# Macaron block: two top-2 expert FFNs around a linear recurrent unit

A Trainium2 kernel in raw Bass, and a series of changes to it. Each change is traced through the code, then its result is given.

The kernel keeps four sequences of 1024 tokens in `xres` and runs them through an expert feed-forward, a linear recurrence and a second expert feed-forward. In each feed-forward pass, normalised rows are scattered by indirect DMA into per-expert regions of `rows_dram`, then `expert_tiles` works through 39 tiles of 256 rows, some unrolled and some in a `Fori` loop. For each tile the sync queue loads `xt`, the tensor engine transposes and multiplies split fp16 operands into PSUM, the scalar and vector engines build the gated activation, and the pool queue scatters `yout` to `y_dram`. Each token's two expert outputs are then loaded into `yin` and added to `xres`. All order between engines and DMAs comes from hand-written semaphore counts, and `link` makes the vector engine wait for its own earlier instruction.

## The inputs

The reference program's inputs, by name, type and shape:

~~~text
L0_attn_inputs: float32 [4, 1024, 128]
L0_attn_nu_log: float32 [128]
L0_attn_theta_log: float32 [128]
L0_attn_B_re: float32 [128, 128]
L0_attn_B_im: float32 [128, 128]
L0_attn_C_re: float32 [128, 128]
L0_attn_C_im: float32 [128, 128]
L0_attn_D: float32 [128]
L0_attn_gamma_log: float32 [128]
L0_ffn_router_w: float32 [8, 128]
L0_ffn_router_b: float32 [8]
L0_ffn_w1: float32 [8, 1024, 128]
L0_ffn_b1: float32 [8, 1024]
L0_ffn_w2: float32 [8, 128, 512]
L0_ffn_b2: float32 [8, 128]
~~~

## The kernel

This version passes the check below. Parts that the changes do not touch are left out, as marked.

~~~python
from contextlib import ExitStack
import concourse.bass as bass
from concourse import mybir
FP32 = mybir.dt.float32
FP16 = mybir.dt.float16
I32 = mybir.dt.int32
ACT = mybir.ActivationFunctionType
ALU = mybir.AluOpType
AX = mybir.AxisListType.X
P = 128
BATCH, SEQ = 4, 1024
TOK = BATCH * SEQ
GT = SEQ // P
NE, HID, TOPK = 8, 512, 2
HB = HID // P
SLOT = 256
NTILE = TOPK * TOK // SLOT + NE - 1
REG = TOK + SLOT
ROWW = P + 2
WS = 16.0
OUTSIDE = 1 << 20
BIG = 3.0e38
TWO_PI = 6.283185307179586
PI = 3.14159274
LOG2_E, LN2_HIGH, LN2_LOW = 1.4426950408889634, 0.693359375, -2.12194440e-4
TWO_PI_PARTS = (6.28125, 0.0019350051879882812, 3.0199159819e-7)
EPS = 1e-5
BUFS = 2
STEP = 4
PEEL = 6
H0, H1 = 1, 1 + (NTILE - PEEL) // STEP
REST = PEEL + (H1 - H0) * STEP
HALF = SEQ // 2
CHUNK = 4
NC = SEQ // CHUNK
CQ = GT // CHUNK
TURNS = SEQ.bit_length() - 1
def macaron_block(nc, x, nu_log, theta_log, b_re, b_im, c_re_t, c_im_t, d_vec, gamma_log,
                  router_t, router_b, w1_t, b1_t, w2_t, b2, out):
    ctx = ExitStack()
    with ctx:
        def sb(name, shape, dt=FP32):
            return ctx.enter_context(nc.sbuf_tensor(name, shape, dt))
        def sem(name):
            return ctx.enter_context(nc.semaphore(name))
        rows_dram = [nc.dram_tensor(f"rows{f}", [NE * REG + SLOT, ROWW], FP32, kind="Internal").ap() for f in range(2)]
        y_dram = [nc.dram_tensor(f"y{f}", [TOPK * TOK, P], FP32, kind="Internal").ap() for f in range(2)]
        xres = sb("xres", [P, BATCH, GT, P])
        yin = sb("yin", [P, 2, TOPK, GT, P])
        xn = sb("xn", [P, 2, GT, P])
        xnt = sb("xnt", [P, 3, SEQ])
        rows = sb("rows", [P, TOPK, BATCH, GT, ROWW])
        bn = sb("bn", [P, GT, 6])
        mv = sb("mv", [P, 2, GT, 2])
# ... lines 55 to 57 left out
        shift = sb("shift", [P, 2, GT])
        ident = sb("ident", [P, P])
        ident16 = sb("ident16", [P, P], FP16)
        before = sb("before", [P, P], FP16)
        ones16 = sb("ones16", [P, P], FP16)
        w1h = sb("w1h", [P, NE * 2 * HID], FP16)
        w1l = sb("w1l", [P, NE * 2 * HID], FP16)
        w2h = sb("w2h", [P, NE * HB * P], FP16)
        w2l = sb("w2l", [P, NE * HB * P], FP16)
        wst = sb("wst", [P, 2, 2 * HID + HB * P])
        b1g = sb("b1g", [P, NE, 2 * HB])
        bias = sb("bias", [P, STEP, 2 * HB])
        b2p = sb("b2p", [2, NE * P], FP16)
        rwt = sb("rwt", [P, NE])
        rbb = sb("rbb", [P, NE])
        rev_i = sb("rev_i", [P, 2 * NE + NTILE], I32)
        rev_f = sb("rev_f", [P, 2 * NE + NTILE])
        dest_i = sb("dest_i", [P, TOPK, BATCH, GT], I32)
        lg = sb("lg", [P, GT, NE])
        m1 = sb("m1", [P, GT])
        m2 = sb("m2", [P, GT])
        rr = sb("rr", [P, GT])
        oh1 = sb("oh1", [P, GT, NE])
        oh2 = sb("oh2", [P, GT, NE])
        tmp8 = sb("tmp8", [P, GT, NE])
        oh = sb("oh", [P, 2, GT, NE], FP16)
        seen = sb("seen", [P, 2, BATCH + 1, NE], FP16)
        seen1 = sb("seen1", [P, NE])
        dif = sb("dif", [P, 2, GT])
        edif = sb("edif", [P, 2, GT])
        den = sb("den", [P, GT])
        wk = sb("wk", [P, TOPK, GT])
        slotf = sb("slotf", [P, GT, NE])
        slot1 = sb("slot1", [P, GT])
# ... lines 92 to 120 left out
        trig = sb("trig", [P, 8, TURNS])
        turns_i = sb("turns_i", [P, TURNS], I32)
        ex = sb("ex", [P, 3, 4])
        ex_i = sb("ex_i", [P, 2, 4], I32)
        radius = sb("radius", [P, 3])
        power = sb("power", [P, 4, CHUNK])
        ctab = sb("ctab", [P, NC])
        stab = sb("stab", [P, NC])
        states = sb("states", [P, 2, 2, NC + 1])
        b2b = yin[0:2, 0, :, :, :].rearrange("p k t d -> p k (t d)")
        b2h = yin[0:2, 1, :, :, :].rearrange("p k t d -> p k (t d)").bitcast(FP16)
        ge_hi, ge_lo = [b[:, :, :].rearrange("p j s -> p (j s)")[:, 0:NTILE * NE].rearrange("p (t e) -> p t e", e=NE)
                        for b in (gate, act)]
        gate_flat, act_flat = [b[:, :, :].rearrange("p j s -> p (j s)") for b in (gate, act)]
        rot = [gate_flat[:, i * NC:(i + 1) * NC] for i in range(4)]
        yre, yim = [act_flat[:, i * NC:(i + 1) * NC] for i in range(2)]
        scaled = [b[:, i * P:(i + 1) * P] for b in (gate_flat, act_flat) for i in range(2 * HID // P)]
        acth = sb("acth", [P, BUFS, HB, SLOT], FP16)
        actl = sb("actl", [P, BUFS, HB, SLOT], FP16)
        bank = [ctx.enter_context(nc.psum_tensor(f"bank{i}", [P, 512], FP32)) for i in range(8)]
        up_ps, y_ps, t_ps = bank[0:4], bank[4:6], bank[6:8]
        rows16 = rows[:, :, :, :, 0:P].bitcast(FP16)
        xt16 = xt[:, :, :, 0:P].bitcast(FP16)
        logit_ps, rank_ps = bank[2], bank[3]
        t16 = [t[:, :].bitcast(FP16) for t in t_ps]
        s_xin = [sem(f"s_xin{g}") for g in range(BATCH)]
        s_small = sem("s_small")
# ... lines 148 to 152 left out
        s_wh = sem("s_wh")
        s_wl = sem("s_wl")
        s_b1u = sem("s_b1u")
        s_rstd = sem("s_rstd")
        s_xn = sem("s_xn")
        s_tr = sem("s_tr")
        s_xnt = sem("s_xnt")
        s_hi = sem("s_hi")
        s_low = sem("s_low")
        s_ypair = sem("s_ypair")
        s_logit = sem("s_logit")
        s_lg = sem("s_lg")
        s_dif = sem("s_dif")
        s_edif = sem("s_edif")
        s_oh = sem("s_oh")
        s_rank = sem("s_rank")
        s_slot = sem("s_slot")
        s_sent = sem("s_sent")
        s_cnt = sem("s_cnt")
# ... lines 172 to 182 left out
        s_acth = [sem(f"s_acth{i}") for i in range(2)]
        s_actl = [sem(f"s_actl{i}") for i in range(2)]
        s_down = sem("s_down")
        s_yout = sem("s_yout")
        s_ygo = sem("s_ygo")
        s_xgo = sem("s_xgo")
        s_ysent = [sem(f"s_ysent{i}") for i in range(STEP)]
        s_yin = [[sem(f"s_yin{i}_{k}") for k in range(TOPK)] for i in range(2)]
        s_x1 = sem("s_x1")
        s_x1_pool = sem("s_x1_pool")
        s_row = sem("s_row")
        s_bpow = sem("s_bpow")
        s_btr = sem("s_btr")
        s_bt = sem("s_bt")
        s_bu = sem("s_bu")
        s_bud = sem("s_bud")
        s_prod = sem("s_prod")
        s_cx = sem("s_cx")
        s_x2 = sem("s_x2")
        s_x3 = sem("s_x3")
        s_out = sem("s_out")
        order = [("ffn", 0, g) for g in range(BATCH)]
        order += [("lru", 0, 0), ("lru", 0, 1)]
        for g in range(BATCH):
            order += [("ffn", 1, g)] + ([("lru", 0, g + 2)] if g + 2 < BATCH else [])
        number = {inst: n for n, inst in enumerate(order)}
        def xnt_of(n):
            kind, f, g = order[n]
            return g % 2 if kind == "lru" else 2
        def sent_before(f, tile):
            count = lambda n: (n - tile % STEP + STEP - 1) // STEP
            return f * count(NTILE) + count(tile)
        def added(n):
            if 0 < n < BATCH:
                return s_x1_pool, n
            return s_x1, 1 if n == 0 else n - BATCH + 2
        def wait(eng, semaphore, value):
            if not (isinstance(value, int) and value <= 0):
                eng.wait_ge(semaphore, value)
        def expert_tiles(eng, f, tile):
            def peeled(t):
                tile(t, t, lambda u: f * NTILE + t + u, lambda u, each: each * sent_before(f, t + u))
            for t in range(PEEL):
                peeled(t)
            with eng.Fori(H0, H1) as h:
                made = {}
                def value(step, const):
                    if (step, const) not in made:
                        made[step, const] = eng.snap(h * step + const)
                    return made[step, const]
                for t in range(PEEL, PEEL + STEP):
                    tile(t, value(STEP, t - STEP), lambda u: value(STEP, f * NTILE + t + u - STEP),
                         lambda u, each: value(each, each * (sent_before(f, t + u) - 1)))
            for t in range(REST, NTILE):
                peeled(t)
        block = ctx.enter_context(nc.Block())
        @block.sync
        def _(sp):
            small = [(rwt[:, :], router_t), (rbb[:, :], router_b.partition_broadcast(P)),
                     (b1g[:, :, :], b1_t), (b2b[:, 0, :], b2.partition_broadcast(2)),
                     (b_pow[:, 0, 0, :], b_re), (b_pow[:, 1, 0, :], b_im), (c_pow[:, 0, 0, :], c_re_t), (c_pow[:, 1, 0, :], c_im_t),
                     (vec[:, 0:1], nu_log), (vec[:, 1:2], theta_log), (vec[:, 3:4], d_vec), (vec[:, 2:3], gamma_log)]
            for g in range(BATCH):
                for c in range(2):
                    ts = slice(c * GT // 2, (c + 1) * GT // 2)
                    sp.dma_start(xres[:, g, ts, :], x[g].rearrange("(p t) d -> p t d", p=P)[:, ts, :])\
                        .then_inc(s_xin[g], 16)
                if g == 0:
                    for dst, src in small:
                        sp.dma_start(dst, src).then_inc(s_small, 16)
            for e in range(NE):
                if e >= 2:
                    sp.wait_ge(s_wl, 2 * (e - 1))
                sp.dma_start(wst[:, e % 2, 0:2 * HID], w1_t[:, e, :]).then_inc(s_w[e % 2], 16)
                sp.dma_start(wst[:, e % 2, 2 * HID:], w2_t[:, e, :]).then_inc(s_w[e % 2], 16)
            for f in range(2):
                sp.wait_ge(s_tab, f + 1)
                for e in range(NE):
                    row0 = sp.value_load(pad_i[0:1, f, e:e + 1], min_val=0, max_val=NE * REG - SLOT)
                    sp.dma_start(rows_dram[f][bass.ds(row0, SLOT), :].rearrange("(p r) w -> p r w", r=2),
                                 padrow[:, :, :]).then_inc(s_pad, 16)
                sp.dma_start(rows_dram[f][NE * REG:NE * REG + SLOT, :].rearrange("(p r) w -> p r w", r=2),
                             padrow[:, :, :]).then_inc(s_pad, 16)
                def load(t, s, n, dma):
                    row0 = sp.value_load(toff_i[0:1, f, bass.ds(s, 1)], min_val=0, max_val=NE * REG)
                    if t == 0:
                        sp.wait_ge(s_pad, 16 * (NE + 1) * (f + 1))
                        sp.wait_ge(s_sent, 16 * TOPK * BATCH * GT * (f + 1))
                    wait(sp, s_t, n(1 - STEP))
                    wait(sp, s_dest, n(1 - STEP))
                    sp.dma_start(xt[:, t % STEP, :, :],
                                 rows_dram[f][bass.ds(row0, SLOT), :].rearrange("(p r) w -> p r w", r=2))\
                        .then_inc(s_xt[t % STEP], 16)
                    expert = sp.value_load(tex_i[0:1, f, bass.ds(s, 1)], min_val=0, max_val=NE - 1)
                    wait(sp, s_act[HB - 1], n(1 - STEP))
                    sp.dma_start(bias[:, t % STEP, :].unsqueeze(1), b1g[:, bass.ds(expert, 1), :])\
                        .then_inc(s_bias[t % STEP], 16)
                sp.wait_ge(s_b1u, 1)
                expert_tiles(sp, f, load)
                for t in range(NTILE - STEP, NTILE):
                    sp.wait_ge(s_ysent[t % STEP], 32 * (sent_before(f, t) + 1))
                for g in range(BATCH):
                    n = f * BATCH + g
                    if n >= 2:
                        sp.wait_ge(*added(n - 2))
                    for k in range(TOPK):
                        sp.dma_start(yin[:, n % 2, k, :, :],
                                     y_dram[f].rearrange("(k b p t) d -> k b p t d", k=TOPK, b=BATCH, p=P)[k, g])\
                            .then_inc(s_yin[n % 2][k], 16)
            for g in range(BATCH):
                sp.wait_ge(*added(BATCH + g))
                sp.dma_start(out[g].rearrange("(p t) d -> p t d", p=P), xres[:, g, :, :]).then_inc(s_out, 16)
            sp.wait_ge(s_out, 16 * BATCH)
        @block.gpsimd
        def _(pool):
            pool.memset(ident[:, :], 0.0).then_inc(s_pool, 1)
            pool.memset(before[:, :], 1.0).then_inc(s_pool, 1)
            pool.iota(rev_i[:, 0:NE], pattern=[[-1, NE]], base=NE, channel_multiplier=0).then_inc(s_pool, 1)
            pool.iota(rev_i[:, NE:2 * NE], pattern=[[REG, NE]], base=0, channel_multiplier=0).then_inc(s_pool, 1)
            pool.iota(rev_i[:, 2 * NE:], pattern=[[1, NTILE]], base=0, channel_multiplier=0).then_inc(s_pool, 1)
            pool.iota(dest_i[:, :, :, :], pattern=[[TOK, TOPK], [SEQ, BATCH], [1, GT]], base=0,
                      channel_multiplier=GT).then_inc(s_pool, 1)
            pool.wait_ge(s_pool, 2)
            pool.affine_select(out=ident[:, :], in_=ident[:, :], compare_op=ALU.not_equal, fill=1.0, base=0,
                               pattern=[[-1, P]], channel_multiplier=1).then_inc(s_pool, 1)
            pool.affine_select(out=before[:, :], in_=before[:, :], compare_op=ALU.is_gt, fill=0.0, base=0,
                               pattern=[[1, P]], channel_multiplier=-1).then_inc(s_pool, 1)
            pool.memset(ones16[:, :], 1.0).then_inc(s_pool, 1)
            for m in range(TURNS):
                ins = pool.memset(double[:, m:m + 1], float(1 << m))
            ins.then_inc(s_pool, 1)
            def send_rows(f, g):
                pool.wait_ge(s_slot, f * BATCH + g + 1)
                for k in range(TOPK):
                    if k > 0:
                        pool.wait_ge(s_row, f * BATCH + g + 1)
                    for t in range(GT):
                        pool.indirect_dma_start(
                            out=rows_dram[f], out_offset=bass.IndirectOffsetOnAxis(ap=slot_i[:, k, f, g, t:t + 1], axis=0),
                            in_=rows[:, k, g, t, :], in_offset=None).then_inc(s_sent, 16)
            last_row = pool.to_reg(TOPK * TOK - 1)
            def take_meta(t, n, dma):
                pool.wait_ge(s_xt[t % STEP], dma(STEP, 16))
                wait(pool, s_ysent[t % STEP], dma(0, 32))
                pool.sem_inc(s_xgo, 1)
                pool.tensor_copy(dest[:, t % STEP, :], xt[:, t % STEP, :, P])
                pool.tensor_copy(weight[:, t % STEP, :], xt[:, t % STEP, :, P + 1]).then_inc(s_dest, 1)
            def send_y(f, t, n):
                pool.wait_ge(s_yout, n(1))
                pool.sem_inc(s_ygo, 1)
                for r in range(2):
                    pool.indirect_dma_start(
                        out=y_dram[f],
                        out_offset=bass.IndirectOffsetOnAxis(ap=dest[:, t % STEP, r:r + 1], axis=0),
                        in_=yout[:, t % STEP, r, :], in_offset=None, bounds_check=last_row,
                        oob_is_err=False).then_inc(s_ysent[t % STEP], 16)
            def pair_outputs(f, g):
                n = f * BATCH + g
                for k in range(TOPK):
                    pool.wait_ge(s_yin[n % 2][k], 16 * (n // 2 + 1))
                pool.tensor_tensor(yin[:, n % 2, 0, :, :], yin[:, n % 2, 0, :, :], yin[:, n % 2, 1, :, :],
                                   ALU.add).then_inc(s_ypair, 1)
            def add_outputs(f, g):
                n = f * BATCH + g
                pool.wait_ge(s_ypair, n + 1)
                pool.tensor_tensor(xres[:, g, :, :], xres[:, g, :, :], yin[:, n % 2, 0, :, :], ALU.add)\
                    .then_inc(s_x1_pool, 1)
            for f in range(2):
                for g in range(BATCH):
                    send_rows(f, g)
                take_meta(0, lambda u: f * NTILE + u, lambda u, each: each * sent_before(f, u))
                def tile(t, s, n, dma):
                    if t + 1 < NTILE:
                        take_meta(t + 1, lambda u: n(u + 1), lambda u, each: dma(u + 1, each))
                    send_y(f, t, n)
                expert_tiles(pool, f, tile)
                for g in range(BATCH if f == 0 else 0):
                    pair_outputs(f, g)
                    if g > 0:
                        add_outputs(f, g)
        @block.scalar
        def _(act_e):
            def normalise(n):
                kind, f, g = order[n]
                act_e.wait_ge(s_rstd, n + 1)
                if n >= 2:
                    act_e.wait_ge(s_tr, 2 * (n - 1))
                    kind2, f2, g2 = order[n - 2]
                    if kind2 == "ffn":
                        act_e.wait_ge(s_low, f2 * BATCH + g2 + 1)
                for t in range(GT):
                    ins = nc.scalar.activation(xn[:, n % 2, t, :], xres[:, g, t, :], ACT.Identity,
                                               scale=rstd[:, n % 2, t:t + 1], bias=shift[:, n % 2, t:t + 1])
                    if t % 4 == 3:
                        ins.then_inc(s_xn, 1)
            def transposed(n):
                kind, f, g = order[n]
                if kind == "ffn" and f * BATCH + g > 0:
                    act_e.wait_ge(s_logit, f * BATCH + g)
                if kind == "lru" and g >= 2:
# ... lines 383 to 386 left out
            def high_part(f, g):
                n = number["ffn", f, g]
                act_e.wait_ge(s_xn, 2 * n + 2)
                if f > 0:
                    act_e.wait_ge(s_sent, 16 * TOPK * BATCH * GT)
                nc.scalar.copy(rows16[:, 0, g, :, 0:P], xn[:, n % 2, :, :]).then_inc(s_hi, 1)
            def rows_of(f, g):
# ... lines 394 to 396 left out
            def table_for(function, n):
                nc.scalar.activation(unused[:, n:n + 1], ones8[:, 0:1], function)
            def second_row(f, g):
                act_e.wait_ge(s_low, f * BATCH + g + 1)
                nc.scalar.copy(rows16[:, 1, g, :, :], rows16[:, 0, g, :, :]).then_inc(s_row, 1)
# ... lines 402 to 412 left out
            for g in range(BATCH):
# ... lines 414 to 417 left out
                for e in (2 * g, 2 * g + 1):
                    weight_high(e)
            nc.scalar.mul(b2b[:, 1, :], b2b[:, 0, :], WS * WS).then_inc(s_b2, 1)
            act_e.wait_ge(s_b2, 1)
            nc.scalar.copy(b2h[:, 0, 0:NE * P], b2b[:, 1, :]).then_inc(s_b2, 1)
            act_e.wait_ge(s_b2, 2)
            nc.scalar.mul(b2h[:, 1, 0:NE * P], b2h[:, 0, 0:NE * P], ident[0:2, 0:1]).then_inc(s_b2, 1)
            def gates(t, j, n):
                act_e.wait_ge(s_up[j], n(1))
# ... lines 427 to 452 left out
            for f in range(2):
# ... lines 454 to 472 left out
                expert_tiles(act_e, f, tile)
                t = NTILE - 1
                weighted(t, lambda u: f * NTILE + t + u, lambda u, each: each * sent_before(f, t + u))
        @block.vector
        def _(dve):
            count = [0]
            def link(ins):
                count[0] += 1
                ins.then_inc(s_chain, 1)
                dve.wait_ge(s_chain, count[0])
            V = nc.vector
            def over_e(a):
                return a.unsqueeze(2).to_broadcast([P, GT, NE])
            def over_t(a):
                return a.unsqueeze(1).to_broadcast([P, GT, NE])
            V.memset(ones8[:, :], 1.0).then_inc(s_ones, 1)
            V.memset(seen[:, :, 0, :], 0.0)
            link(V.memset(padrow[:, :, :], 0.0))
            link(V.memset(padrow[:, :, P:P + 1], float(OUTSIDE)))
            dve.wait_ge(s_pool, 9)
            V.tensor_copy(ident16[:, :], ident[:, :]).then_inc(s_const, 1)
            link(V.tensor_copy(rev_f[:, :], rev_i[:, :]))
            for k in range(TOPK):
                for g in range(BATCH):
                    ins = V.tensor_copy(rows[:, k, g, :, P:P + 1],
                                        dest_i[:, k, g, :].unsqueeze(2))
            link(ins)
            def measure(n):
                kind, f, g = order[n]
                for t in range(GT):
                    ins = V.bn_stats(bn[:, t, :], xres[:, g, t, :])
                link(ins)
                for t in range(GT):
# ... lines 506 to 523 left out
            def statistics(n):
                measure(n)
                scales(n, 1)
# ... lines 527 to 552 left out
            def weights_and_slots(f, g):
                q = f * BATCH + g
                dve.wait_ge(s_edif, q + 1)
                link(V.tensor_scalar(den[:, :], edif[:, q % 2, :], 1.0, 2.0 * WS * WS, ALU.add, ALU.mult))
                link(V.reciprocal(wk[:, 0, :], den[:, :]))
                link(V.tensor_tensor(wk[:, 1, :], wk[:, 0, :], edif[:, q % 2, :], ALU.mult))
                for k in range(TOPK):
                    link(V.tensor_copy(rows[:, k, g, :, P + 1:P + 2], wk[:, k, :].unsqueeze(2)))
                dve.wait_ge(s_rank, q + 1)
                link(V.tensor_tensor(slotf[:, :, :], rank_ps[:, 0:GT * NE].rearrange("p (t e) -> p t e", e=NE),
                                     over_t(rev_f[:, NE:2 * NE]), ALU.add))
                for k, o in enumerate((oh1, oh2)):
                    link(V.tensor_tensor(tmp8[:, :, :], slotf[:, :, :], o[:, :, :], ALU.mult))
                    link(V.tensor_reduce(slot1[:, :], tmp8[:, :, :], AX, ALU.add))
                    ins = V.tensor_copy(slot_i[:, k, f, g, :], slot1[:, :])
                    if k == 0:
                        link(ins)
                ins.then_inc(s_slot, 1)
            def tile_table(f):
                dve.wait_ge(s_cnt, f + 1)
                link(V.tensor_copy(cnt[:, :], rank_ps[:, 128:128 + NE]))
                link(V.tensor_scalar(cnt_i[:, :], cnt[:, :], float(SLOT - 1), None, ALU.add))
                link(V.tensor_scalar(cnt_i[:, :], cnt_i[:, :], SLOT.bit_length() - 1, None, ALU.logical_shift_right))
                link(V.tensor_copy(ntile[:, :], cnt_i[:, :]))
                link(V.tensor_tensor_scan(upto[:, :], ones8[:, :], ntile[:, :], 0.0, ALU.mult, ALU.add))
                link(V.tensor_tensor(pad_i[:, f, :], cnt[:, :], rev_f[:, NE:2 * NE], ALU.add))
                tiles = rev_f[:, 2 * NE:]
                def grid(a):
                    return a.unsqueeze(1).to_broadcast([P, NTILE, NE])
                link(V.tensor_tensor(ge_hi[:, :, :], tiles.unsqueeze(2).to_broadcast([P, NTILE, NE]),
                                     grid(upto[:, :]), ALU.is_ge))
                link(V.tensor_reduce(tex[:, :], ge_hi[:, :, :], AX, ALU.add))
                link(V.tensor_tensor(ntile[:, :], upto[:, :], ntile[:, :], ALU.subtract))
                link(V.tensor_tensor(ge_lo[:, :, :], tiles.unsqueeze(2).to_broadcast([P, NTILE, NE]),
                                     grid(ntile[:, :]), ALU.is_ge))
                link(V.tensor_tensor(ge_lo[:, :, :], ge_lo[:, :, :], ge_hi[:, :, :], ALU.subtract))
                link(V.scalar_tensor_tensor(base8[:, :], ntile[:, :], -float(SLOT), rev_f[:, NE:2 * NE],
                                            ALU.mult, ALU.add))
                link(V.tensor_tensor(ge_lo[:, :, :], ge_lo[:, :, :], grid(base8[:, :]), ALU.mult))
                link(V.tensor_reduce(toff[:, :], ge_lo[:, :, :], AX, ALU.add))
                link(V.scalar_tensor_tensor(toff[:, :], tiles, float(SLOT), toff[:, :], ALU.mult, ALU.add))
                unused = ge_hi[:, :, NE - 1]
                link(V.scalar_tensor_tensor(ge_lo[:, :, 0], tiles, -float(SLOT), unused, ALU.mult, ALU.mult))
                link(V.scalar_tensor_tensor(ge_lo[:, :, 0], unused, float(NE * REG), ge_lo[:, :, 0],
                                            ALU.mult, ALU.add))
                link(V.tensor_tensor(toff_i[:, f, :], toff[:, :], ge_lo[:, :, 0], ALU.add))
                V.tensor_scalar(tex_i[:, f, :], tex[:, :], float(NE - 1), None, ALU.min).then_inc(s_tab, 1)
                dve.wait_ge(s_tab, f + 1)
            def weight_low(e):
                for i, (hi, lo, a, b) in enumerate(((w1h, w1l, 0, 2 * HID), (w2h, w2l, 2 * HID, 2 * HID + HB * P))):
                    w = b - a
                    dve.wait_ge(s_wh, 2 * e + i + 1)
                    V.scalar_tensor_tensor(lo[:, e * w:(e + 1) * w], wst[:, e % 2, a:b], WS, hi[:, e * w:(e + 1) * w],
                                           ALU.mult, ALU.subtract).then_inc(s_wl, 1)
# ... lines 607 to 627 left out
            def magnitudes():
                exponential(lam[:, 0:3], vec[:, 0:3], 3)
                link(V.tensor_scalar(lam[:, 0:1], lam[:, 0:1], -1.0, None, ALU.mult))
                exponential(radius[:, 0:1], lam[:, 0:1], 1)
                link(V.tensor_tensor(radius[:, 1:2], radius[:, 0:1], radius[:, 0:1], ALU.mult))
                link(V.tensor_tensor(radius[:, 2:3], radius[:, 1:2], radius[:, 1:2], ALU.mult))
                V.tensor_scalar(diag_d[:, :], ident[:, :], vec[:, 3:4], None, ALU.mult)
                for i in range(2):
                    V.tensor_scalar(b_pow[:, i, 0, :], b_pow[:, i, 0, :], lam[:, 2:3], None, ALU.mult)
                V.memset(states[:, :, :, 0:1], 0.0)
                link(V.tensor_scalar(c_pow[:, 1, 0, :], c_pow[:, 1, 0, :], -1.0, None, ALU.mult))
            def turns_of_angle():
                dve.wait_ge(s_pool, 10)
                link(V.tensor_scalar(angle, double[:, :], lam[:, 1:2], None, ALU.mult))
                link(V.tensor_scalar(turns_i[:, :], angle, 1.0 / TWO_PI, None, ALU.mult))
                link(V.tensor_copy(turns, turns_i[:, :]))
                for part in TWO_PI_PARTS:
                    link(V.scalar_tensor_tensor(angle, turns, -part, angle, ALU.mult, ALU.add))
                link(V.tensor_scalar(half, angle, 0.5, None, ALU.mult))
                link(V.tensor_tensor(square, half, half, ALU.mult))
                by_power, factorial = ([1.0], [1.0]), 1.0
                for i in range(2, 18):
                    factorial *= i
                    by_power[(i + 1) % 2].insert(0, (-1.0 if (i // 2) % 2 else 1.0) / factorial)
                of_sine, of_cosine = by_power
                pair = ((sine, of_sine), (cosine, of_cosine))
                for acc, c in pair:
                    ins = V.tensor_scalar(acc, square, c[0], None, ALU.mult)
                link(ins)
                for i in range(1, len(of_sine) - 1):
                    for acc, c in pair:
                        ins = V.scalar_tensor_tensor(acc, acc, c[i], square, ALU.add, ALU.mult)
                    link(ins)
                for acc, c in pair:
                    ins = V.tensor_scalar(acc, acc, c[-1], None, ALU.add)
                link(ins)
                link(V.tensor_tensor(sine, sine, half, ALU.mult))
                V.scalar_tensor_tensor(s_all, sine, 2.0, cosine, ALU.mult, ALU.mult)
                link(V.scalar_tensor_tensor(c_all, sine, -2.0, sine, ALU.mult, ALU.mult))
                link(V.tensor_scalar(c_all, c_all, 1.0, None, ALU.add))
                link(V.tensor_tensor(turns, c_all, c_all, ALU.mult))
                link(V.tensor_tensor(square, s_all, s_all, ALU.mult))
                link(V.tensor_tensor(square, square, turns, ALU.add))
                link(V.tensor_scalar(square, square, -0.5, 1.5, ALU.mult, ALU.add))
                V.tensor_tensor(c_all, c_all, square, ALU.mult)
                link(V.tensor_tensor(s_all, s_all, square, ALU.mult))
# ... lines 674 to 701 left out
                    c_n, s_n = c_all[:, a:a + 1], s_all[:, a:a + 1]
                    V.tensor_scalar(rot[0][:, 0:n], stab[:, 0:n], s_n, None, ALU.mult)
                    link(V.tensor_scalar(rot[1][:, 0:n], ctab[:, 0:n], s_n, None, ALU.mult))
                    V.scalar_tensor_tensor(ctab[:, n:2 * n], ctab[:, 0:n], c_n, rot[0][:, 0:n],
                                           ALU.mult, ALU.subtract)
                    link(V.scalar_tensor_tensor(stab[:, n:2 * n], stab[:, 0:n], c_n, rot[1][:, 0:n],
                                                ALU.mult, ALU.add))
            def add_outputs(f, g):
                n = f * BATCH + g
                if f == 0 and g > 0:
                    dve.wait_ge(*added(n))
                    return
                dve.wait_ge(s_ypair, n + 1)
                V.tensor_tensor(xres[:, g, :, :], xres[:, g, :, :], yin[:, n % 2, 0, :, :], ALU.add).then_inc(s_x1, 1)
                dve.wait_ge(*added(n))
            def recurrence(g):
                dve.wait_ge(s_bu, g + 1)
                w_re, w_im = [ps[:, 0:NC].rearrange("n (q p) -> n p q", q=CQ) for ps in up_ps[0:2]]
                by_chunk = lambda a: a.rearrange("n (p q) -> n p q", q=CQ)
                V.tensor_tensor(by_chunk(rot[0]), by_chunk(ctab[:, :]), w_re, ALU.mult)
                V.tensor_tensor(by_chunk(rot[1]), by_chunk(stab[:, :]), w_im, ALU.mult)
                V.tensor_tensor(by_chunk(rot[2]), by_chunk(ctab[:, :]), w_im, ALU.mult)
                V.tensor_tensor(by_chunk(rot[3]), by_chunk(stab[:, :]), w_re, ALU.mult).then_inc(s_bud, 1)
                dve.wait_ge(s_bud, g + 1)
                V.tensor_tensor(rot[0], rot[0], rot[1], ALU.add)
                link(V.tensor_tensor(rot[2], rot[2], rot[3], ALU.subtract))
                decay = radius[:, 2:3].to_broadcast([P, NC])
                V.tensor_tensor_scan(yre, decay, rot[0], 0.0, ALU.mult, ALU.add)
                link(V.tensor_tensor_scan(yim, decay, rot[2], 0.0, ALU.mult, ALU.add))
                for r, y, tab in zip(rot, (yre, yim, yre, yim), (ctab, stab, stab, ctab)):
                    ins = V.tensor_tensor(r, y, tab[:, :], ALU.mult)
                link(ins)
                if g >= 2:
                    dve.wait_ge(s_cx, 2 * (g - 1))
                V.tensor_tensor(states[:, g % 2, 0, 1:], rot[0], rot[1], ALU.subtract)
                V.tensor_tensor(states[:, g % 2, 1, 1:], rot[2], rot[3], ALU.add).then_inc(s_prod, 1)
                dve.wait_ge(s_prod, g + 1)
# ... lines 739 to 745 left out
            def first_statistics(g):
                dve.wait_ge(s_xin[g], 32)
                statistics(g)
# ... lines 749 to 757 left out
                    weight_low(2 * g - 2)
                weights_and_slots(0, g)
                if g > 0:
                    weight_low(2 * g - 1)
            tile_table(0)
            for e in (NE - 2, NE - 1):
                weight_low(e)
            dve.wait_ge(s_b2, 3)
            link(V.tensor_tensor(b2b[:, 0, :], b2b[:, 1, :], b2h[:, 0, 0:NE * P], ALU.subtract))
            V.scalar_tensor_tensor(b2p[:, :], b2b[:, 0, :], ident[0:2, 1:2], b2h[:, 1, 0:NE * P],
                                   ALU.mult, ALU.add).then_inc(s_b2, 1)
            magnitudes()
            turns_of_angle()
            def take_tile(t, n):
                dve.wait_ge(s_t, n(1))
                V.tensor_copy(xt_t[:, t % BUFS, :, :].rearrange("p a s -> p (a s)"),
                              t16[t % BUFS][:, 0:2 * SLOT]).then_inc(s_xtt, 1)
            def activate(t, j, n):
                wait(dve, s_actl[j // 2], n(0))
                dve.wait_ge(s_gate[j], n(1))
                V.scalar_tensor_tensor(act[:, j, :], up_ps[j][:, SLOT:], bias[:, t % STEP, HB + j:HB + j + 1],
                                       gate[:, j, :], ALU.add, ALU.mult).then_inc(s_act[j], 1)
            def act_low(t, half, n):
                dve.wait_ge(s_acth[half], n(1))
                h2 = slice(2 * half, 2 * half + 2)
                V.tensor_tensor(actl[:, t % BUFS, h2, :], act[:, h2, :], acth[:, t % BUFS, h2, :],
                                ALU.subtract).then_inc(s_actl[half], 1)
            def tile(t, s, n, dma):
                if 0 < t < NTILE - 1:
                    take_tile(t + 1, lambda u: n(u + 1))
                for j in range(3):
                    activate(t, j, n)
                act_low(t, 0, n)
                activate(t, 3, n)
                if t == 0:
                    take_tile(t + 1, lambda u: n(u + 1))
                act_low(t, 1, n)
            for f in range(2):
                if f > 0:
                    power_matrices()
                    turn_tables()
                    for g in range(2):
                        add_outputs(0, g)
                        statistics(number["lru", 0, g])
                    add_outputs(0, 2)
                    measure(number["lru", 0, 2])
                    recurrence(0)
                    for g in range(BATCH):
                        ffn = number["ffn", 1, g]
                        add_recurrence(g)
                        measure(ffn)
                        scales(ffn, 2 if g + 2 < BATCH else 1)
                        if 0 < g < BATCH - 1:
                            weights_and_slots(1, g - 1)
                        if g + 1 < BATCH:
                            recurrence(g + 1)
                        if g == 0:
                            add_outputs(0, 3)
                            measure(number["lru", 0, 3])
                        row_parts(1, g)
                        choose(1, g)
                        if g >= BATCH - 2:
                            weights_and_slots(1, g)
                    tile_table(1)
                take_tile(0, lambda u: f * NTILE + u)
                expert_tiles(dve, f, tile)
            for g in range(BATCH):
                n = BATCH + g
                for k in range(TOPK):
                    dve.wait_ge(s_yin[n % 2][k], 16 * (n // 2 + 1))
                    ins = V.tensor_tensor(xres[:, g, :, :], xres[:, g, :, :], yin[:, n % 2, k, :, :], ALU.add)
                    if k < TOPK - 1:
                        link(ins)
                ins.then_inc(s_x1, 1)
        @block.tensor
        def _(pe):
            T = nc.tensor
            def transpose_rows(n):
                for c in range(2):
                    pe.wait_ge(s_xn, 2 * n + c + 1)
                    if n >= 1:
                        pe.wait_ge(s_xnt, 2 * (n - 1) + c + 1)
                    for j in range(4):
                        ins = T.transpose(t_ps[c][:, j * P:(j + 1) * P], xn[:, n % 2, 4 * c + j, :], ident[:, :])
                    ins.then_inc(s_tr, 1)
            def logits(f, g):
# ... lines 844 to 851 left out
            def rank(f, g):
# ... lines 853 to 862 left out
                T.matmul(ranks, ones16[:, :], seen[:, f, g, :].unsqueeze(1).to_broadcast([P, GT, NE]),
                         start=False, stop=True).then_inc(s_rank, 1)
                if g == BATCH - 1:
                    pe.wait_ge(s_lg, q + 1)
                    pe.wait_ge(s_slot, q + 1)
                    T.matmul(rank_ps[:, 128:128 + NE], ones16[:, :], seen[:, f, BATCH, :],
                             start=True, stop=True).then_inc(s_cnt, 1)
            pe.wait_ge(s_const, 1)
            transpose_rows(0)
# ... lines 872 to 877 left out
            def lru_matrices():
                pe.wait_ge(s_bpow, 1)
                pe.wait_ge(s_yout, NTILE)
                for i in range(2):
                    for k in range(CHUNK):
# ... lines 883 to 902 left out
            def cx(g, from_tokens):
# ... lines 904 to 907 left out
                for q in range(CQ):
# ... lines 909 to 920 left out
                    if not from_tokens:
                        ins.then_inc(s_cx, 1)
            def transpose_tile(t, n, landed):
                pe.wait_ge(s_xt[t % STEP], landed)
                for a in range(2):
                    for r in range(2):
# ... lines 927 to 934 left out
            def up(e_reg, t, n):
                for j in range(HB):
                    for half in range(2):
                        at = pe.snap(e_reg * (2 * HID) + (half * HID + j * P))
                        if t < 2 and j == 0 and half == 0:
                            pe.wait_ge(s_xtt, n(1))
                        if half == 0:
                            wait(pe, s_act[j], n(0))
                        o = up_ps[j][:, half * SLOT:(half + 1) * SLOT]
                        T.matmul(o, w1h[:, bass.ds(at, P)], xt_t[:, t % BUFS, 0, :], start=True, stop=False)
                        T.matmul(o, w1h[:, bass.ds(at, P)], xt_t[:, t % BUFS, 1, :], start=False, stop=False)
                        ins = T.matmul(o, w1l[:, bass.ds(at, P)], xt_t[:, t % BUFS, 0, :], start=False, stop=True)
                    ins.then_inc(s_up[j], 1)
            def down(e_reg, t, n):
                at = [pe.snap(e_reg * (HB * P) + c * P) for c in range(HB)]
                bias_at = pe.snap(e_reg * P)
                pe.wait_ge(s_actl[1], n(1))
                for r in range(2):
                    o = y_ps[t % BUFS][:, r * P:(r + 1) * P]
                    rs = slice(r * P, (r + 1) * P)
                    T.matmul(o, ones16[0:2, :], b2p[:, bass.ds(bias_at, P)], start=True, stop=False)
                    for c in range(HB):
                        T.matmul(o, acth[:, t % BUFS, c, rs], w2h[:, bass.ds(at[c], P)], start=False, stop=False)
                        T.matmul(o, acth[:, t % BUFS, c, rs], w2l[:, bass.ds(at[c], P)], start=False, stop=False)
                        ins = T.matmul(o, actl[:, t % BUFS, c, rs], w2h[:, bass.ds(at[c], P)], start=False,
                                       stop=(c == HB - 1))
                ins.then_inc(s_down, 1)
            def tile(f, t, s, n, dma, kept):
                if 0 < t < NTILE - 1:
                    transpose_tile(t + 1, lambda u: n(u + 1), dma(1 + STEP, 16))
                e_reg = expert_of(f, s)
                up(e_reg, t, n)
                if t == 0:
                    transpose_tile(t + 1, lambda u: n(u + 1), dma(1 + STEP, 16))
                if t >= 1:
                    last = kept["expert"] if t - 1 in kept else expert_of(f, s - 1)
                    down(last, t - 1, lambda u: n(u - 1))
                kept.clear()
                kept[t] = True
                kept["expert"] = e_reg
            for f in range(2):
# ... lines 976 to 1024 left out
def kernel(**inputs):
# ... lines 1026 to 1031 left out
    for name, a in _laid_out(inputs):
        a = np.ascontiguousarray(a)
        arrays[f"in_{name}"] = a
        args.append(nc.dram_tensor(f"in_{name}", a.shape, mb.dt.from_np(a.dtype), kind="ExternalInput").ap())
    args.append(nc.dram_tensor("out_0", (BATCH, SEQ, P), mb.dt.float32, kind="ExternalOutput").ap())
# ... lines 1037 to 1040 left out
~~~

## The check

Each version is built for the chip and then run in the instruction-level simulator with its race detector on. The run must end, and the outputs must be finite and agree with the reference within bounds. A version can fail by a data race (a PSUM bank conflict among them), a semaphore race, a deadlock, NaN or inf, wrong values, a read of memory that it has not written, or a refusal by the build. The simulator fills memory that was never written with NaN and refuses most reads of bytes that still belong to an earlier tile.

## Change 1, to the kernel above

~~~diff
--- before.py
+++ after.py
@@ -67,7 +67,7 @@
         wst = sb("wst", [P, 2, 2 * HID + HB * P])
         b1g = sb("b1g", [P, NE, 2 * HB])
         bias = sb("bias", [P, STEP, 2 * HB])
-        b2p = sb("b2p", [2, NE * P], FP16)
+        b2p = sb("b2p", [P, NE * P], FP16)
         rwt = sb("rwt", [P, NE])
         rbb = sb("rbb", [P, NE])
         rev_i = sb("rev_i", [P, 2 * NE + NTILE], I32)
@@ -213,9 +213,7 @@
             count = lambda n: (n - tile % STEP + STEP - 1) // STEP
             return f * count(NTILE) + count(tile)
         def added(n):
-            if 0 < n < BATCH:
-                return s_x1_pool, n
-            return s_x1, 1 if n == 0 else n - BATCH + 2
+            return s_x1, n + 1
         def wait(eng, semaphore, value):
             if not (isinstance(value, int) and value <= 0):
                 eng.wait_ge(semaphore, value)
@@ -336,17 +334,6 @@
                         out_offset=bass.IndirectOffsetOnAxis(ap=dest[:, t % STEP, r:r + 1], axis=0),
                         in_=yout[:, t % STEP, r, :], in_offset=None, bounds_check=last_row,
                         oob_is_err=False).then_inc(s_ysent[t % STEP], 16)
-            def pair_outputs(f, g):
-                n = f * BATCH + g
-                for k in range(TOPK):
-                    pool.wait_ge(s_yin[n % 2][k], 16 * (n // 2 + 1))
-                pool.tensor_tensor(yin[:, n % 2, 0, :, :], yin[:, n % 2, 0, :, :], yin[:, n % 2, 1, :, :],
-                                   ALU.add).then_inc(s_ypair, 1)
-            def add_outputs(f, g):
-                n = f * BATCH + g
-                pool.wait_ge(s_ypair, n + 1)
-                pool.tensor_tensor(xres[:, g, :, :], xres[:, g, :, :], yin[:, n % 2, 0, :, :], ALU.add)\
-                    .then_inc(s_x1_pool, 1)
             for f in range(2):
                 for g in range(BATCH):
                     send_rows(f, g)
@@ -356,10 +343,6 @@
                         take_meta(t + 1, lambda u: n(u + 1), lambda u, each: dma(u + 1, each))
                     send_y(f, t, n)
                 expert_tiles(pool, f, tile)
-                for g in range(BATCH if f == 0 else 0):
-                    pair_outputs(f, g)
-                    if g > 0:
-                        add_outputs(f, g)
         @block.scalar
         def _(act_e):
             def normalise(n):
@@ -488,6 +471,7 @@
             V.memset(ones8[:, :], 1.0).then_inc(s_ones, 1)
             V.memset(seen[:, :, 0, :], 0.0)
             link(V.memset(padrow[:, :, :], 0.0))
+            link(V.memset(b2p[:, :], 0.0))
             link(V.memset(padrow[:, :, P:P + 1], float(OUTSIDE)))
             dve.wait_ge(s_pool, 9)
             V.tensor_copy(ident16[:, :], ident[:, :]).then_inc(s_const, 1)
@@ -708,12 +692,14 @@
                                                 ALU.mult, ALU.add))
             def add_outputs(f, g):
                 n = f * BATCH + g
-                if f == 0 and g > 0:
-                    dve.wait_ge(*added(n))
-                    return
-                dve.wait_ge(s_ypair, n + 1)
-                V.tensor_tensor(xres[:, g, :, :], xres[:, g, :, :], yin[:, n % 2, 0, :, :], ALU.add).then_inc(s_x1, 1)
-                dve.wait_ge(*added(n))
+                for k in range(TOPK):
+                    dve.wait_ge(s_yin[n % 2][k], 16 * (n // 2 + 1))
+                    ins = V.tensor_tensor(xres[:, g, :, :], xres[:, g, :, :], yin[:, n % 2, k, :, :], ALU.add)
+                    if k < TOPK - 1:
+                        link(ins)
+                ins.then_inc(s_x1, 1)
+                if f == 0:
+                    dve.wait_ge(s_x1, n + 1)
             def recurrence(g):
                 dve.wait_ge(s_bu, g + 1)
                 w_re, w_im = [ps[:, 0:NC].rearrange("n (q p) -> n p q", q=CQ) for ps in up_ps[0:2]]
@@ -764,7 +750,7 @@
                 weight_low(e)
             dve.wait_ge(s_b2, 3)
             link(V.tensor_tensor(b2b[:, 0, :], b2b[:, 1, :], b2h[:, 0, 0:NE * P], ALU.subtract))
-            V.scalar_tensor_tensor(b2p[:, :], b2b[:, 0, :], ident[0:2, 1:2], b2h[:, 1, 0:NE * P],
+            V.scalar_tensor_tensor(b2p[0:2, :], b2b[:, 0, :], ident[0:2, 1:2], b2h[:, 1, 0:NE * P],
                                    ALU.mult, ALU.add).then_inc(s_b2, 1)
             magnitudes()
             turns_of_angle()
@@ -822,13 +808,7 @@
                 take_tile(0, lambda u: f * NTILE + u)
                 expert_tiles(dve, f, tile)
             for g in range(BATCH):
-                n = BATCH + g
-                for k in range(TOPK):
-                    dve.wait_ge(s_yin[n % 2][k], 16 * (n // 2 + 1))
-                    ins = V.tensor_tensor(xres[:, g, :, :], xres[:, g, :, :], yin[:, n % 2, k, :, :], ALU.add)
-                    if k < TOPK - 1:
-                        link(ins)
-                ins.then_inc(s_x1, 1)
+                add_outputs(1, g)
         @block.tensor
         def _(pe):
             T = nc.tensor
@@ -952,7 +932,7 @@
                 for r in range(2):
                     o = y_ps[t % BUFS][:, r * P:(r + 1) * P]
                     rs = slice(r * P, (r + 1) * P)
-                    T.matmul(o, ones16[0:2, :], b2p[:, bass.ds(bias_at, P)], start=True, stop=False)
+                    T.matmul(o, ones16[:, :], b2p[:, bass.ds(bias_at, P)], start=True, stop=False)
                     for c in range(HB):
                         T.matmul(o, acth[:, t % BUFS, c, rs], w2h[:, bass.ds(at[c], P)], start=False, stop=False)
                         T.matmul(o, acth[:, t % BUFS, c, rs], w2l[:, bass.ds(at[c], P)], start=False, stop=False)
~~~

The change moves every addition of FFN outputs into `xres` to the vector engine, counted on `s_x1` alone, and widens `b2p` to `P` partitions so that the bias matmul in `down` contracts over all of them. Two things are to be checked: whether `s_x1` reaches `n + 1` exactly when addition `n` is done, and whether `b2p` outside rows `0:2` holds zeros before `down` reads it.

`add_outputs` issues two additions; the first goes through `link`, so the second reads a finished `xres`, and only the second carries `.then_inc(s_x1, 1)`. The vector engine calls it for n = 0, 1, 2, 3 and, after the last pass, for 4 to 7. Its queue is strict FIFO (the Trainium skill, "PSUM — Partial Sum Buffer"), and additions 0 to 3 are each followed by `dve.wait_ge(s_x1, n + 1)`. So `s_x1` stands at n + 1 once addition n is done. `sp` holds load n on `s_x1 >= n - 1`, which frees slot `n % 2` and leaves one load in flight per `s_yin` semaphore. The stores wait for 5 to 8, and eight increments come.

`link(V.memset(b2p[:, :], 0.0))` completes before the vector engine goes on; the later write touches only `b2p[0:2, :]`. `down` waits for `s_actl[1]`, which `act_low` raises later on that same queue. `ones16` is 1.0 on all 128 partitions, set before the ninth `s_pool` count, so rows 2 to 127 add exact zeros to the bias.

Verdict: it passes the check.

Result: the version passed the check.

## Change 2, on top of change 1

~~~diff
--- before.py
+++ after.py
@@ -127,6 +127,8 @@
         ctab = sb("ctab", [P, NC])
         stab = sb("stab", [P, NC])
         states = sb("states", [P, 2, 2, NC + 1])
+        late = rows[:, :, :, :, :].rearrange("p k b t w -> p (k b t w)")[:, 0:2 * TOPK * SEQ]\
+            .rearrange("p (i k t d) -> p i k t d", i=2, k=TOPK, t=GT)
         b2b = yin[0:2, 0, :, :, :].rearrange("p k t d -> p k (t d)")
         b2h = yin[0:2, 1, :, :, :].rearrange("p k t d -> p k (t d)").bitcast(FP16)
         ge_hi, ge_lo = [b[:, :, :].rearrange("p j s -> p (j s)")[:, 0:NTILE * NE].rearrange("p (t e) -> p t e", e=NE)
@@ -159,7 +161,6 @@
         s_xnt = sem("s_xnt")
         s_hi = sem("s_hi")
         s_low = sem("s_low")
-        s_ypair = sem("s_ypair")
         s_logit = sem("s_logit")
         s_lg = sem("s_lg")
         s_dif = sem("s_dif")
@@ -189,7 +190,6 @@
         s_ysent = [sem(f"s_ysent{i}") for i in range(STEP)]
         s_yin = [[sem(f"s_yin{i}_{k}") for k in range(TOPK)] for i in range(2)]
         s_x1 = sem("s_x1")
-        s_x1_pool = sem("s_x1_pool")
         s_row = sem("s_row")
         s_bpow = sem("s_bpow")
         s_btr = sem("s_btr")
@@ -200,6 +200,7 @@
         s_cx = sem("s_cx")
         s_x2 = sem("s_x2")
         s_x3 = sem("s_x3")
+        s_x4 = sem("s_x4")
         s_out = sem("s_out")
         order = [("ffn", 0, g) for g in range(BATCH)]
         order += [("lru", 0, 0), ("lru", 0, 1)]
@@ -233,6 +234,8 @@
                          lambda u, each: value(each, each * (sent_before(f, t + u) - 1)))
             for t in range(REST, NTILE):
                 peeled(t)
+        def outputs_of(n):
+            return late if n >= BATCH + 2 else yin
         block = ctx.enter_context(nc.Block())
         @block.sync
         def _(sp):
@@ -282,15 +285,18 @@
                 for g in range(BATCH):
                     n = f * BATCH + g
                     if n >= 2:
-                        sp.wait_ge(*added(n - 2))
+                        sp.wait_ge(*added(min(n - 2, BATCH - 1)))
                     for k in range(TOPK):
-                        sp.dma_start(yin[:, n % 2, k, :, :],
+                        sp.dma_start(outputs_of(n)[:, n % 2, k, :, :],
                                      y_dram[f].rearrange("(k b p t) d -> k b p t d", k=TOPK, b=BATCH, p=P)[k, g])\
                             .then_inc(s_yin[n % 2][k], 16)
             for g in range(BATCH):
-                sp.wait_ge(*added(BATCH + g))
-                sp.dma_start(out[g].rearrange("(p t) d -> p t d", p=P), xres[:, g, :, :]).then_inc(s_out, 16)
-            sp.wait_ge(s_out, 16 * BATCH)
+                for c in range(2):
+                    ts = slice(c * GT // 2, (c + 1) * GT // 2)
+                    sp.wait_ge(s_x4, 2 * g + c + 1)
+                    sp.dma_start(out[g].rearrange("(p t) d -> p t d", p=P)[:, ts, :], xres[:, g, ts, :])\
+                        .then_inc(s_out, 16)
+            sp.wait_ge(s_out, 16 * 2 * BATCH)
         @block.gpsimd
         def _(pool):
             pool.memset(ident[:, :], 0.0).then_inc(s_pool, 1)
@@ -808,7 +814,17 @@
                 take_tile(0, lambda u: f * NTILE + u)
                 expert_tiles(dve, f, tile)
             for g in range(BATCH):
-                add_outputs(1, g)
+                n = BATCH + g
+                for k in range(TOPK):
+                    dve.wait_ge(s_yin[n % 2][k], 16 * (n // 2 + 1))
+                for c in range(2):
+                    ts = slice(c * GT // 2, (c + 1) * GT // 2)
+                    for k in range(TOPK):
+                        ins = V.tensor_tensor(xres[:, g, ts, :], xres[:, g, ts, :], outputs_of(n)[:, n % 2, k, ts, :],
+                                              ALU.add)
+                        if k < TOPK - 1:
+                            link(ins)
+                    ins.then_inc(s_x4, 1)
         @block.tensor
         def _(pe):
             T = nc.tensor
~~~

The change loads the last two groups' outputs into `late`, a view of `rows`, without waiting for `yin` to be freed, and adds and stores the final result in halves counted on `s_x4`. Two things are to be checked: whether all uses of `rows` are over before `late` is written, and whether each count awaited on `s_yin` proves that the load about to be read has landed.

`late` covers 4096 of the 8320 elements that `rows` holds per partition. `send_rows` reads `rows` in 64 sends a pass, each adding 16 to `s_sent`, after waits on `s_slot` and `s_row`. Before the second pass's first tile, `sp` waits for 2048, the total of both passes, so every send has finished. The reuse of `rows` is ordered.

`sp` now holds load n on `added(min(n - 2, BATCH - 1))`. For n = 4 that is `s_x1 >= 3`; for n = 5, 6 and 7 it is `s_x1 >= 4`, which addition 3 meets. Loads 4 and 6 both count on `s_yin[0][k]`, and load 6 no longer waits for addition 4.

For n = 4 the vector engine waits for `s_yin[0][0]` to reach 48. Loads 0 and 2 leave 32, so any 16 of the 32 increments of loads 4 and 6 suffice. The Trainium skill, "DMA: Bandwidth & Descriptors", says that a later DMA's early engine completions can fill an earlier one's count. The wait can pass while part of `yin[:, 0, 0]` is stale, on the chip too: a semaphore race.

Verdict: it fails with a semaphore race.

Result: the version failed with a semaphore race.

~~~text
SemaphoreRace: DVE (I-4499) waits for semaphore $167 s_yin0_0 >= 48, which can be met by SP (I-1153) (incremented it to 48) and also by SP (I-1159) (incremented it to 64): on hardware the wait may pass after either.
~~~

## Change 3, on top of change 1

This one passes the check and is taken as given; later changes start from it.

~~~diff
--- before.py
+++ after.py
@@ -159,7 +159,6 @@
         s_xnt = sem("s_xnt")
         s_hi = sem("s_hi")
         s_low = sem("s_low")
-        s_ypair = sem("s_ypair")
         s_logit = sem("s_logit")
         s_lg = sem("s_lg")
         s_dif = sem("s_dif")
@@ -189,7 +188,6 @@
         s_ysent = [sem(f"s_ysent{i}") for i in range(STEP)]
         s_yin = [[sem(f"s_yin{i}_{k}") for k in range(TOPK)] for i in range(2)]
         s_x1 = sem("s_x1")
-        s_x1_pool = sem("s_x1_pool")
         s_row = sem("s_row")
         s_bpow = sem("s_bpow")
         s_btr = sem("s_btr")
~~~

## Change 4, on top of change 3

~~~diff
--- before.py
+++ after.py
@@ -127,6 +127,8 @@
         ctab = sb("ctab", [P, NC])
         stab = sb("stab", [P, NC])
         states = sb("states", [P, 2, 2, NC + 1])
+        late = rows[:, :, :, :, :].rearrange("p k b t w -> p (k b t w)")[:, 0:2 * TOPK * SEQ]\
+            .rearrange("p (i k t d) -> p i k t d", i=2, k=TOPK, t=GT)
         b2b = yin[0:2, 0, :, :, :].rearrange("p k t d -> p k (t d)")
         b2h = yin[0:2, 1, :, :, :].rearrange("p k t d -> p k (t d)").bitcast(FP16)
         ge_hi, ge_lo = [b[:, :, :].rearrange("p j s -> p (j s)")[:, 0:NTILE * NE].rearrange("p (t e) -> p t e", e=NE)
@@ -198,6 +200,8 @@
         s_cx = sem("s_cx")
         s_x2 = sem("s_x2")
         s_x3 = sem("s_x3")
+        s_x4 = sem("s_x4")
+        s_late = [[sem(f"s_late{i}_{k}") for k in range(TOPK)] for i in range(2)]
         s_out = sem("s_out")
         order = [("ffn", 0, g) for g in range(BATCH)]
         order += [("lru", 0, 0), ("lru", 0, 1)]
@@ -231,6 +235,10 @@
                          lambda u, each: value(each, each * (sent_before(f, t + u) - 1)))
             for t in range(REST, NTILE):
                 peeled(t)
+        def outputs_of(n):
+            return late if n >= BATCH + 2 else yin
+        def landed(n, k):
+            return (s_late[n % 2][k], 1) if n >= BATCH + 2 else (s_yin[n % 2][k], n // 2 + 1)
         block = ctx.enter_context(nc.Block())
         @block.sync
         def _(sp):
@@ -280,15 +288,18 @@
                 for g in range(BATCH):
                     n = f * BATCH + g
                     if n >= 2:
-                        sp.wait_ge(*added(n - 2))
+                        sp.wait_ge(*added(min(n - 2, BATCH - 1)))
                     for k in range(TOPK):
-                        sp.dma_start(yin[:, n % 2, k, :, :],
+                        sp.dma_start(outputs_of(n)[:, n % 2, k, :, :],
                                      y_dram[f].rearrange("(k b p t) d -> k b p t d", k=TOPK, b=BATCH, p=P)[k, g])\
-                            .then_inc(s_yin[n % 2][k], 16)
+                            .then_inc(landed(n, k)[0], 16)
             for g in range(BATCH):
-                sp.wait_ge(*added(BATCH + g))
-                sp.dma_start(out[g].rearrange("(p t) d -> p t d", p=P), xres[:, g, :, :]).then_inc(s_out, 16)
-            sp.wait_ge(s_out, 16 * BATCH)
+                for c in range(2):
+                    ts = slice(c * GT // 2, (c + 1) * GT // 2)
+                    sp.wait_ge(s_x4, 2 * g + c + 1)
+                    sp.dma_start(out[g].rearrange("(p t) d -> p t d", p=P)[:, ts, :], xres[:, g, ts, :])\
+                        .then_inc(s_out, 16)
+            sp.wait_ge(s_out, 16 * 2 * BATCH)
         @block.gpsimd
         def _(pool):
             pool.memset(ident[:, :], 0.0).then_inc(s_pool, 1)
@@ -806,7 +817,18 @@
                 take_tile(0, lambda u: f * NTILE + u)
                 expert_tiles(dve, f, tile)
             for g in range(BATCH):
-                add_outputs(1, g)
+                n = BATCH + g
+                for k in range(TOPK):
+                    semaphore, times = landed(n, k)
+                    dve.wait_ge(semaphore, 16 * times)
+                for c in range(2):
+                    ts = slice(c * GT // 2, (c + 1) * GT // 2)
+                    for k in range(TOPK):
+                        ins = V.tensor_tensor(xres[:, g, ts, :], xres[:, g, ts, :], outputs_of(n)[:, n % 2, k, ts, :],
+                                              ALU.add)
+                        if k < TOPK - 1:
+                            link(ins)
+                    ins.then_inc(s_x4, 1)
         @block.tensor
         def _(pe):
             T = nc.tensor
~~~

The change loads the last two groups' outputs into `late`, a view of `rows`, under their own semaphores `s_late`, and adds and stores the final result in halves counted on `s_x4`. Two things are to be checked: whether every access to `rows` is over before `sp` loads into `late`, and whether each count awaited through `landed` can be reached only by the load it stands for.

`late` takes 4096 of the 8320 elements that `rows` holds per partition. In `weights_and_slots` the copies into `rows` are linked before `s_slot` rises, and `second_row` finishes its copy before `s_row` rises; `send_rows` awaits both before the sends that read those rows. A pass has 2 × 4 × 8 = 64 sends of 16 counts. At tile 0 of the second pass `sp` waits for `s_sent` to reach 2048, the whole total, so every send is complete long before loads 6 and 7. There is no third pass to write `rows` again.

`landed` gives loads 6 and 7 the semaphores `s_late[0][k]` and `s_late[1][k]`, each raised by one load and awaited at 16. `s_yin[0][k]` counts loads 0, 2, 4 to 16, 32, 48: load 2 waits for addition 0 and load 4 for addition 2. `s_yin[1][k]` counts loads 1, 3, 5, held by additions 1 and 3. No two loads on one semaphore are in flight together.

`s_x4` rises twice per group, to 8, and `sp` awaits 1 to 8 in that order; eight stores bring `s_out` to 128.

Verdict: it passes the check.

Result: the version passed the check.
